# A change to a kernel

A Trainium2 kernel in raw Bass. Each change is traced through the code before it is run; then its result is given, and at the end why.

## The inputs

From the reference program:

~~~python
kernel_name = 'mk_xattn_ffn_d1_seqx_r4_953d0d'
~~~

The reference program's inputs, by name, type and shape:

~~~text
x: float32 [16, 256, 256]
fside_BxSxS_0: float32 [16, 256, 256]
ctx_1024: float32 [16, 256, 256]
L0_xattn_Wq: float32 [256, 256]
L0_xattn_bq: float32 [256]
L0_xattn_Wk: float32 [256, 256]
L0_xattn_bk: float32 [256]
L0_xattn_Wv: float32 [256, 256]
L0_xattn_bv: float32 [256]
L0_xattn_Wp: float32 [256, 256]
L0_xattn_bp: float32 [256]
L0_ffn_w_router: float32 [256, 8]
L0_ffn_w_gating: float32 [256, 8]
L0_ffn_w_gate: float32 [8, 256, 1024]
L0_ffn_w_up: float32 [8, 256, 1024]
L0_ffn_w_down: float32 [8, 1024, 256]
~~~

## The kernel

This version passes the check below. Parts that the changes do not touch are left out, as marked.

~~~python
from contextlib import ExitStack
import concourse.bass as bass
from concourse import mybir
ALU = mybir.AluOpType
ACT = mybir.ActivationFunctionType
AX = mybir.AxisListType
F32 = mybir.dt.float32
F32R = mybir.dt.float32r
F16 = mybir.dt.float16
BF16 = mybir.dt.bfloat16
P = 128
SLOTS = 4
# ... lines 13 to 15 left out
def kernel_body(nc, x, ctx1, ctx2, Wq, bq, Wk, bk, Wv, bv, Wp, bp, w_router, w_gating,
                              w_gate, w_up, w_down, out):
    B, N, D = x.shape
    E, _, F = w_gate.shape
    HD = 16
    H = D // HD
    QT = N // P
    KC = 4
# ... lines 24 to 30 stand in the diff
    HS = SLOTS * HD
    VW = 3 * HD + 1
    OCT = 8
    NOCT = STEPS // OCT
    DVE_LOW = (1, 3, 5, 7)
    SCALE = float(HD) ** -0.5
    T = B * N
    assert (N, D, H, B) == (256, 256, 16, 16) and F == 1024 and E == 8
    GB = 4
# ... lines 40 to 57 left out
    with ExitStack() as ctx:
        def sem(name):
            return ctx.enter_context(nc.semaphore(name))
        def sb(name, shape, dt=F32):
            return ctx.enter_context(nc.sbuf_tensor(name, shape, dt))
# ... lines 63 to 70 left out
        Pt = [sb(f"Pt{i}", [P, 2 * N]) for i in range(RING)]
        Pt_lo = [sb(f"Pt_lo{i}", [P, 2 * N], F16) for i in range(RING)]
        ident = sb("ident", [P, P])
        zeros = sb("zeros", [P, 4, 16])
        ident_r = sb("ident_r", [P, P], F32R)
# ... lines 76 to 87 left out
        XN = sb("XN", [P, QT, D])
        C1 = sb("C1", [P, QT, D])
        xT_hi, xT_lo = sb("xT_hi", [P, DC, N], F32R), sb("xT_lo", [P, DC, N], F32R)
        cT_hi, cT_lo = sb("cT_hi", [P, DC, N], F32R), sb("cT_lo", [P, DC, N], F32R)
        QK = sb("QK", [P, QT, D])
# ... lines 93 to 101 stand in the diff
        negmax = sb("negmax", [P, 2, 4])
        avs = sb("avs", [P, OCT, HD])
        rsum = sb("rsum", [P, OCT])
        ATT = sb("ATT", [P, QT, D])
        zT_hi, zT_lo = sb("zT_hi", [P, DC, N], F32R), sb("zT_lo", [P, DC, N], F32R)
# ... lines 107 to 122 left out
        cwT = sb("cwT", [E, N])
        ps_s = [pb(f"ps_s{i}", [P, NK]) for i in range(2)]
        ps_t = [pb(f"ps_t{i}", [P, 2 * N]) for i in range(2)]
        ps_a = pb("ps_a", [P, 512])
        ps_o = pb("ps_o", [P, DC, N])
        ps_m = [pb(f"ps_m{i}", [P, 512]) for i in range(2)]
        ps_gu = [ps_s[1], ps_t[1]]
# ... lines 130 to 133 left out
        xh, xl = sb("xh", [P, DC, GB, N], F32R), sb("xl", [P, DC, GB, N], F32R)
        acc = sb("acc", [P, DC, GB, N])
        hf = [sb(f"hf{i}", [P, N]) for i in range(FC)]
        h_hi = [sb(f"h_hi{i}", [P, N], F32R) for i in range(FC)]
        h_lo = [sb(f"h_lo{i}", [P, N], F32R) for i in range(FC)]
        cwb = sb("cwb", [P, GB, N])
        wout = sb("wout", [P, DC, N])
        yt = [sb(f"yt{i}", [P, QT, D]) for i in range(GB - 1)] + [X]
        class Count:
            def __init__(self, name, per):
                self.sem, self.per = sem(name), per
        fw_in = [Count(f"fw_in{n}", 16 * UPT) for n in range(3)]
        wh_done = Count("wh_done", 3 * UPT); wl_done = Count("wl_done", 3 * UPT)
        xhl_in = [Count(f"xhl_in{k}", 32) for k in range(GB)]
        cwb_in = [Count(f"cwb_in{k}", 16 * EPT) for k in range(GB)]
        CHUNKS = FC * STEPS
        gu_ps = Count("gu_ps", CHUNKS); tanh_done = Count("tanh_done", CHUNKS); gate_done = Count("gate_done", CHUNKS)
        hf_done = Count("hf_done", CHUNKS); hh_done = Count("hh_done", CHUNKS); hl_done = Count("hl_done", CHUNKS)
        d_ps = Count("d_ps", CHUNKS)
        wout_done = Count("wout_done", STEPS)
        acc_done = Count("acc_done", STEPS)
        acc_zero = sem("acc_zero"); y_ps = sem("y_ps"); y_done = sem("y_done")
        x1t_in = [sem(f"x1t_in{k}") for k in range(GB)]; y_out = [sem(f"y_out{k}") for k in range(GB)]
        w_in = sem("w_in"); const_ready = sem("const_ready"); w_split = sem("w_split")
        x_in = Count("x_in", 16); c1_in = Count("c1_in", 16); c2_in = Count("c2_in", 16)
        xr_in = Count("xr_in", 16)
        x1_out = Count("x1_out", 16); x2_out = Count("x2_out", 32); cw_out = Count("cw_out", 16)
        st_done = Count("st_done", 2); mv_done = Count("mv_done", 5); ve_done = Count("ve_done", 1)
        rstd_done = Count("rstd_done", 1); xn_done = Count("xn_done", 2)
        xT_ps = Count("xT_ps", 1); xT_h = Count("xT_h", 1); xT_l = Count("xT_l", 1)
        cT_ps = Count("cT_ps", 1); cT_h = Count("cT_h", 1); cT_l = Count("cT_l", 1)
        q_ps = Count("q_ps", 1); q_done = Count("q_done", 1)
# ... lines 166 to 176 stand in the diff
        avs_done = Count("avs_done", 4); rsum_done = Count("rsum_done", 4); att_done = Count("att_done", 4)
        aT_ps = Count("aT_ps", 1); aT_h = Count("aT_h", 1); aT_l = Count("aT_l", 1)
        o_ps = Count("o_ps", 1); x1_done = Count("x1_done", 1)
        st2_done = Count("st2_done", 2); mv2_done = Count("mv2_done", 5); ve2_done = Count("ve2_done", 1)
        rstd2_done = Count("rstd2_done", 1); x2_done = Count("x2_done", 2)
        x2T_ps = Count("x2T_ps", 1); x2T_h = Count("x2T_h", 1); x2T_l = Count("x2T_l", 1)
        lg_ps = Count("lg_ps", 1); lgs_done = Count("lgs_done", 1); lmax_done = Count("lmax_done", 1); ldif_done = Count("ldif_done", 1)
        lexp_done = Count("lexp_done", 2); lsum_done = Count("lsum_done", 1)
        cprod_done = Count("cprod_done", 1); csum_done = Count("csum_done", 2)
# ... lines 186 to 192 stand in the diff
                self.b, self.fixed = b, isinstance(b, int)
                self.low = b if self.fixed else low
                self.ffn, self.attn, self.last = self.low >= LAG, attn, self.fixed and b == LAG + TURNS - 1
            def has(self, d):
                return self.attn and (not self.fixed or 0 <= self.b + d < B)
            def wait(self, eng, count, d, nth):
                off = d * count.per + nth
                if self.fixed:
                    if self.b * count.per + off > 0:
                        eng.wait_ge(count.sem, self.b * count.per + off)
                else:
                    assert self.low * count.per + off > 0
                    eng.wait_ge(count.sem, self.b * count.per + off)
            def wait_ffn(self, eng, count, nth):
                self.wait(eng, count, -LAG, nth)
            def at(self, d):
                return bass.ds(self.b + d, 1)
        def turns(eng, body, first_weights=None, before_ffn=None, group_end=None):
# ... lines 211 to 224 left out
                body(Turn(b))
            if group_end:
                group_end(LAG + 2 * GB, False)
            with eng.Fori(LAG + 3 * GB, LAG + 4 * GB - 1) as b:
                body(Turn(b, LAG + 3 * GB, attn=False))
# ... lines 230 to 248 stand in the diff
            n, name, _, d = misc(turn, step - 1)
            return (n, name) if name in ("q", "o") else (None, None)
        def one_bank(turn, banks, i):
            return banks[0] if turn.ffn else banks[i % 2]
        def octet_bank(turn, o):
            return ps_a[:] if turn.ffn or o % 2 else ps_o[:].rearrange("p c n -> p (c n)")
        def output_bank(k):
            return ps_m[0][:] if k % 2 else ps_o[:].rearrange("p c n -> p (c n)")
        def wait_read_out(eng, turn, count, d, i):
            turn.wait(eng, count, d, i if turn.ffn else i - 1)
        def bank(n):
# ... lines 260 to 276 stand in the diff
            i = step + ahead
            return (i // STEPS, i % STEPS)
        V_AT = ((3, 5, 0), (0, 14, 1), (1, 22, 1), (2, 30, 1))
        def v_source(o):
            return VF[:, :, o * 4 * HD:(o + 1) * 4 * HD].rearrange("p c (h d) -> p c h d", d=HD)
        def v_rest():
            return vres[:].rearrange("p c (h d) -> p c h d", d=HD)
        def v_part(o, s):
            return VS[:, :, 4 * o:4 * o + 4, s * HD:(s + 1) * HD]
        def by_dve(i):
            return i % OCT in DVE_LOW
        def low_parts(i, dve):
            return sum(by_dve(j) == dve for j in range(i))
        def slots(stack, t, a, b, step):
            return stack[:, t * H:(t + QT) * H, a:b:step, :]
        def heads_twice(flat):
            v = flat.rearrange("p t (h d) -> p (t h) d", d=HD)
            return v.unsqueeze(2).broadcast_to([P, QT * H, 2, HD])
        def heads(flat):
            return flat.rearrange("p t (h d) -> p (t h) d", d=HD)
# ... lines 297 to 301 left out
        def _(eng):
            for n, w in enumerate((Wq, Wk, Wv, Wp)):
# ... lines 304 to 306 left out
            for n, v in enumerate((bq, bk, bv, bp)):
                eng.dma_start(braw[:, n], v.rearrange("(o n) -> o n", o=1).broadcast_to([2, D])).then_inc(w_in, 16)
            def one(v, turn, d):
                return v[turn.at(d)].rearrange("o p t d -> p (o t) d")
            def body(turn):
                for step in range(STEPS):
# ... lines 313 to 322 left out
                    if step == 8 and turn.has(1):
                        turn.wait(eng, v_3, 0, NOCT)
                        eng.dma_start(VF[:, QT:KC, :], one(c2_v, turn, 1)).then_inc(c2_in.sem, 16)
                    if step == 16 and turn.has(-1):
                        turn.wait(eng, x1_done, -1, 1)
                        eng.dma_start(x1_v[:, bass.ds((turn.b - 1) * QT, QT), :], X1[:]).then_inc(x1_out.sem, 16)
                    if step == 24 and turn.has(-1):
                        cols = bass.ds((turn.b - 1) * N, N)
                        turn.wait(eng, x2T_h, -1, 1)
                        eng.dma_start(d_xh[:, :, cols], zT_hi[:].bitcast(F32)).then_inc(x2_out.sem, 16)
                        turn.wait(eng, x2T_l, -1, 1)
                        eng.dma_start(d_xl[:, :, cols], zT_lo[:].bitcast(F32)).then_inc(x2_out.sem, 16)
                    if step == 31 and turn.has(-1):
                        turn.wait(eng, cwT_done, -1, 1)
                        eng.dma_start(d_cw[:, bass.ds((turn.b - 1) * N, N)], cwT[:]).then_inc(cw_out.sem, 16)
                    if turn.ffn:
                        ffn_loads(turn, step)
            def load_weights(n, e, quarter):
                ff = slice(quarter * UF, (quarter + 1) * UF)
# ... lines 342 to 345 left out
            def load_tokens(k, group):
                cols = bass.ds(group * (GB * N) + k * N, N)
                eng.dma_start(xh[:, :, k, :].bitcast(F32), d_xh[:, :, cols]).then_inc(xhl_in[k].sem, 16)
                eng.dma_start(xl[:, :, k, :].bitcast(F32), d_xl[:, :, cols]).then_inc(xhl_in[k].sem, 16)
            def load_combine(k, group, e):
                eng.dma_start(cwb[:, k, :], d_cw[bass.ds(e, 1), bass.ds(group * (GB * N) + k * N, N)]
                              .broadcast_to([P, N])).then_inc(cwb_in[k].sem, 16)
# ... lines 353 to 405 left out
            for count in (x1_out, x2_out, cw_out):
                eng.wait_ge(count.sem, count.per * B)
        @block.tensor
        def _(pe):
# ... lines 410 to 412 left out
            def project(ps, col, width, a, t, w, bias=None):
                if bias is not None:
                    pe.matmul(ps[:, col:col + width], minus_one[:], brow[:, bias].rearrange("p b n -> p (b n)"),
# ... lines 416 to 418 left out
                for act, wt in passes(a, w):
                    for c in range(DC):
                        mm = pe.matmul(ps[:, col:col + width], act[:, c, t * P:(t + 1) * P], wt[:, c, :],
                                       start=(n == 0), stop=(n == last))
                        n += 1
                return mm
            def transpose_in(ps, src):
                for c in range(DC):
                    for t in range(QT):
                        mm = pe.transpose(ps[:, c * N + t * P:c * N + (t + 1) * P],
                                          src[:, t, c * P:(c + 1) * P], ident[:])
                return mm
            def stack_block(stack, t, pair):
                return stack[:, t * H + 2 * pair:t * H + 2 * pair + 2].rearrange("p h s d -> p (h s d)")
            def do_misc(turn, n, name, k, d):
                ps = bank(n)
                wait_bank(pe, turn, n)
                if name == "xT":
                    turn.wait(pe, xn_done, 1, QT)
                    transpose_in(ps, XN).then_inc(xT_ps.sem, 1)
                elif name == "cT":
                    turn.wait(pe, c1_in, 1, 16)
                    transpose_in(ps, C1).then_inc(cT_ps.sem, 1)
                elif name == "q":
                    turn.wait(pe, xT_h, 1, 1)
                    turn.wait(pe, xT_l, 1, 1)
                    project(ps, 0, D, (xT_hi, xT_lo), 0, (wq_hi, wq_lo), slice(0, 1))
                elif name == "kv":
                    turn.wait(pe, cT_h, 1, 1)
                    turn.wait(pe, cT_l, 1, 1)
                    project(ps, 0, 2 * D, (cT_hi, cT_lo), k, (wkv_hi, wkv_lo),
                            slice(1, 3)).then_inc(kv_ps.sem, 1)
                elif name == "kT":
                    if k == 0:
                        for count in (ks_h, ks_l, ms_h, ms_l):
                            turn.wait(pe, count, 1, 1)
                    for t in range(KC):
# ... lines 456 to 477 stand in the diff
                elif name == "o":
                    turn.wait(pe, aT_h, -1, 1)
                    turn.wait(pe, aT_l, -1, 1)
                    project(ps, 0, D, (zT_hi, zT_lo), 0, (wp_hi, wp_lo), slice(3, 4))
                elif name == "x2T":
                    turn.wait(pe, x2_done, -1, QT)
                    transpose_in(ps, XN).then_inc(x2T_ps.sem, 1)
                elif name == "lg":
                    turn.wait(pe, x2T_h, -1, 1)
                    turn.wait(pe, x2T_l, -1, 1)
                    for t in range(QT):
                        col = t * 4 * E
                        for c in range(DC):
                            pe.matmul(ps[:, col:col + 4 * E], zT_hi[:, c, t * P:(t + 1) * P],
                                      wr[:, c].rearrange("p s e -> p (s e)"), start=(c == 0), stop=False)
                        for c in range(DC):
                            mm = pe.matmul(ps[:, col:col + 2 * E], zT_lo[:, c, t * P:(t + 1) * P], wr[:, c, 0, :],
                                           start=False, stop=(c == DC - 1))
                    mm.then_inc(lg_ps.sem, 1)
                elif name == "cwT":
                    turn.wait(pe, cw_done, -1, 1)
                    for t in range(QT):
                        mm = pe.transpose(ps[0:E, t * P:(t + 1) * P], cw[:, t, :], ident[:])
                    mm.then_inc(cwT_ps.sem, 1)
            def finish_misc(n, name):
                a, w, bias, count = {"q": ((xT_hi, xT_lo), (wq_hi, wq_lo), slice(0, 1), q_ps),
                                     "o": ((zT_hi, zT_lo), (wp_hi, wp_lo), slice(3, 4), o_ps)}[name]
                project(bank(n), D, D, a, 1, w, bias).then_inc(count.sem, 1)
            def gate_up(k, w, q):
                ff = slice(q * P, (q + 1) * P)
                for col, name in ((0, "g"), (N, "u")):
                    n = 0
                    for tok, wt in passes((xh, xl), w[name]):
                        for c in range(DC):
                            mm = pe.matmul(ps_gu[q][:, col:col + N], wt[:, c, ff], tok[:, c, k, :],
                                           start=(n == 0), stop=(n == 3 * DC - 1))
                            n += 1
                mm.then_inc(gu_ps.sem, 1)
# ... lines 516 to 526 left out
            def down(turn, step, q):
# ... lines 528 to 533 left out
                for c in range(DC):
                    for n, (hid, wt) in enumerate(passes((h_hi[q], h_lo[q]), W[unit % 2]["d"])):
                        mm = pe.matmul(ps_o[:, c, :], wt[:, q, c * P:(c + 1) * P], hid[:],
                                       start=(q == 0 and c == 0 and n == 0),
                                       stop=(q == FC - 1 and c == DC - 1 and n == 2))
                mm.then_inc(d_ps.sem, 1)
            def before_ffn():
                pe.wait_ge(max_done.sem, LAG * STEPS + AHEAD)
                pe.wait_ge(exp_done.sem, LAG * STEPS)
                for count in (avs_done, rsum_done):
                    pe.wait_ge(count.sem, LAG * NOCT - 1)
# ... lines 545 to 548 left out
            def group_end(first, last):
                pe.wait_ge(wout_done.sem, (first - LAG) * STEPS + (GB * STEPS + 1))
                wait_bank(pe, Turn(first + GB, LAG + GB), 0)
                for k in range(GB):
# ... lines 553 to 555 left out
                    for t in range(QT):
                        for c in range(DC):
                            mm = pe.transpose(output_bank(k)[:, t * D + c * P:t * D + (c + 1) * P], acc[:, c, k, t * P:(t + 1) * P], ident[:])
                    mm.then_inc(y_ps, 1)
                pe.wait_ge(y_done, first - (LAG - GB))
            pe.wait_ge(const_ready, CONSTS)
            pe.wait_ge(w_split, W_PARTS)
            def body(turn):
                for step in range(STEPS):
# ... lines 565 to 569 left out
                    n, name = second_half(turn, step)
                    if name:
                        finish_misc(n, name)
                    d, i = item_at(step, AHEAD)
                    if turn.has(d):
# ... lines 575 to 585 stand in the diff
                        down(turn, step, 1)
# ... lines 587 to 604 stand in the diff
                            mm = pe.matmul(a, Pt_lo[slot][:, col:col + P], VS[:, kc, h, :],
                                           start=False, stop=(kc == KC - 1))
# ... lines 607 to 622 stand in the diff
            def tanh_of(q):
                act.activation(hf[q][:], ps_gu[q][:, 0:N], ACT.Tanh, scale=0.5).then_inc(tanh_done.sem, 1)
            def high_of(q):
                act.activation(h_hi[q][:], hf[q][:], ACT.Copy).then_inc(hh_done.sem, 1)
            def weights_high(w, n):
                act.activation(w["gud"[n]][0][:], raw_weights(n), ACT.Copy).then_inc(wh_done.sem, 1)
# ... lines 629 to 654 left out
            def body(turn):
                for step in range(STEPS):
                    tanh_ahead(turn, step, 0)
                    n, name, k, d = misc(turn, step)
                    ps = bank(n) if name else None
                    if name in ("xT", "cT", "aT", "x2T"):
                        d, full, hi, out_c, used = {
                            "xT": (1, xT_ps, xT_hi, xT_h, (q_ps, 1)),
                            "cT": (1, cT_ps, cT_hi, cT_h, (kv_ps, QT)),
                            "aT": (-1, aT_ps, zT_hi, aT_h, (o_ps, 1)),
                            "x2T": (-1, x2T_ps, zT_hi, x2T_h, (lg_ps, 1))}[name]
                        if name == "x2T":
# ... lines 667 to 669 left out
                        if name == "aT":
                            turn.wait(act, lg_ps, -2, 1)
                            turn.wait(act, x2_out, -2, 32)
                        act.activation(hi[:].rearrange("p c n -> p (c n)"), ps[:], ACT.Copy).then_inc(out_c.sem, 1)
                    if name == "kT":
# ... lines 675 to 714 stand in the diff
                            if o == 0:
                                turn.wait(act, v_done, d, QT)
                                turn.wait(act, c2_in, d, 16)
                            turn.wait(act, av_ps, d - 1, OCT * (o + 1))
                            act.activation(v_part(o, 0), v_source(o), ACT.Copy).then_inc(v_1.sem, 1)
                        if step == at + 1 and turn.has(d):
                            turn.wait(act, v_r, d, o + 1)
                            act.activation(v_part(o, 1), v_rest(), ACT.Copy).then_inc(v_2.sem, 1)
                    if step == 26 and turn.has(-1):
                        turn.wait(act, ldif_done, -1, 1)
                        turn.wait(act, cprod_done, -2, 1)
                        turn.wait(act, lsum_done, -2, 1)
                        for g, scale in enumerate((1.0, GATE_SCALE)):
                            act.activation(lexp[:, :, g, :], ldif[:, :, g, :], ACT.Exp,
                                           scale=scale).then_inc(lexp_done.sem, 1)
# ... lines 730 to 736 stand in the diff
                    high_ahead(turn, step, 1)
# ... lines 738 to 744 stand in the diff
        def _(dve):
            dve.wait_ge(w_in, 16 * 10)
            dve.tensor_copy(bhi[:], braw[:]).then_inc(w_split, 1)
            parts = [(wq_hi[:], wq_lo[:], wraw[:, 0]), (wkv_hi[:, :, 0:D], wkv_lo[:, :, 0:D], wraw[:, 1]),
                     (wkv_hi[:, :, D:2 * D], wkv_lo[:, :, D:2 * D], wraw[:, 2]),
                     (wp_hi[:], wp_lo[:], wraw[:, 3]), (wr[:, :, 0, :], wr[:, :, 1, :], rraw[:])]
            for hi, _, raw in parts:
                dve.tensor_copy(hi, raw).then_inc(w_split, 1)
            for n, (hi, lo, raw) in enumerate(parts):
                dve.wait_ge(w_split, 2 + n)
                dve.tensor_tensor(lo, raw, hi.bitcast(F32), ALU.subtract).then_inc(w_split, 1)
            dve.wait_ge(const_ready, 8)
# ... lines 757 to 763 stand in the diff
                dve.scalar_tensor_tensor(out=hf[q][:], in0=hf[q][:], scalar=1.0, in1=ps_gu[q][:, 0:N],
                                         op0=ALU.add, op1=ALU.mult).then_inc(gate_done.sem, 1)
            def hidden_of(q):
                dve.tensor_tensor(hf[q][:], hf[q][:], ps_gu[q][:, N:2 * N], ALU.mult).then_inc(hf_done.sem, 1)
            def low_of(q):
                dve.tensor_tensor(h_lo[q][:], hf[q][:], h_hi[q][:].bitcast(F32), ALU.subtract).then_inc(hl_done.sem, 1)
            def ahead(turn, step, q, wait_for, work):
# ... lines 771 to 773 left out
            def weigh_output(turn, step):
                if turn.ffn:
# ... lines 776 to 779 left out
                    dve.scalar_tensor_tensor(out=wout[:], in0=ps_o[:], scalar=0.5,
                                             in1=cwb[:, k, :].unsqueeze(1).broadcast_to([P, DC, N]),
# ... lines 782 to 797 left out
            def norm_stats(turn, d, at, step, src, src_in, stt, m, v, st_c, mv_c, ve_c, rs_c):
                if step == at:
# ... lines 800 to 803 left out
                if step == at + 1:
# ... lines 805 to 807 left out
                if step == at + 2:
# ... lines 809 to 813 left out
                if step == at + 3:
# ... lines 815 to 844 left out
            def body(turn):
                for step in range(STEPS):
                    ahead(turn, step, 0, tanh_done, gate_of)
                    if turn.has(-1):
                        norm_stats(turn, -1, 15, step, X1, x1_done, st2, mv2, ve2, st2_done, mv2_done, ve2_done, rstd2_done)
# ... lines 850 to 853 left out
                    if turn.has(d) and i % OCT == OCT - 1:
                        o = i // OCT
                        a = octet_bank(turn, o)[:, 0:OCT * VW].rearrange("p (i w) -> p i w", w=VW)
                        turn.wait(dve, av_ps, d, i + 1)
                        turn.wait(dve, att_done, d, o)
                        dve.tensor_reduce(avs[:], a[:, :, 0:3 * HD].rearrange("p i (s d) -> p i d s", d=HD),
                                          AX.X, ALU.add).then_inc(avs_done.sem, 1)
                        dve.reciprocal(rsum[:], a[:, :, 3 * HD]).then_inc(rsum_done.sem, 1)
                    d, i = item_at(step, -BEHIND - 2)
                    if turn.has(d) and i % OCT == OCT - 1:
# ... lines 864 to 868 left out
                        dve.tensor_tensor(
                            ATT[:, :, o * 4 * HD:(o + 1) * 4 * HD].rearrange("p t (h d) -> p h t d", d=HD),
                            avs[:].rearrange("p (h t) d -> p h t d", t=QT),
                            rsum[:].rearrange("p (h t) -> p h t", t=QT).unsqueeze(3).broadcast_to([P, OCT // QT, QT, HD]),
                            ALU.mult).then_inc(att_done.sem, 1)
                    ahead(turn, step, 0, gate_done, hidden_of)
                    d, i = item_at(step, AHEAD)
                    if turn.has(d):
                        turn.wait(dve, s_ps, d, i + 1)
                        if i % 4 == 0:
                            turn.wait(dve, mq_l, d, i // 4 - 1)
                        dve.tensor_reduce(negmax[:, (i // 4) % 2, i % 4:i % 4 + 1], one_bank(turn, ps_s, i)[:], AX.X, ALU.max,
                                          negate=True).then_inc(max_done.sem, 1)
                    ahead(turn, step, 1, tanh_done, gate_of)
                    d, i = item_at(step, -1)
                    if turn.has(d) and by_dve(i):
                        turn.wait(dve, exp_done, d, i + 1)
                        slot = i % RING
                        dve.tensor_tensor(Pt_lo[slot][:], Pt[slot][:], Pt[slot][:].bitcast(BF16)[:, 1::2],
                                          ALU.subtract).then_inc(lo_dve.sem, 1)
                    ahead(turn, step, 1, gate_done, hidden_of)
                    ahead(turn, step, 0, hh_done, low_of)
                    n, name, k, d = misc(turn, step)
                    ps = bank(n) if name else None
                    if name in ("xT", "cT", "aT", "x2T"):
                        d, hi, lo, hi_c, lo_c, used = {
                            "xT": (1, xT_hi, xT_lo, xT_h, xT_l, (q_ps, 1)),
                            "cT": (1, cT_hi, cT_lo, cT_h, cT_l, (kv_ps, QT)),
                            "aT": (-1, zT_hi, zT_lo, aT_h, aT_l, (o_ps, 1)),
                            "x2T": (-1, zT_hi, zT_lo, x2T_h, x2T_l, (lg_ps, 1))}[name]
                        turn.wait(dve, hi_c, d, 1)
                        turn.wait(dve, used[0], d - 1, used[1])
                        dve.tensor_tensor(lo[:].rearrange("p c n -> p (c n)"), ps[:],
# ... lines 902 to 904 left out
                    if name2 == "o":
                        turn.wait(dve, o_ps, -1, 1)
                        turn.wait(dve, xr_in, -1, 16)
                        dve.tensor_tensor(X1[:], bank(n2)[:].rearrange("p (t n) -> p t n", n=D), X1[:],
                                          ALU.add).then_inc(x1_done.sem, 1)
# ... lines 910 to 916 left out
                    if name == "lg":
                        parts = ps[:, 0:QT * 4 * E].rearrange("p (t s e) -> p t s e", t=QT, s=2)
                        lg = lgs[:].rearrange("p t (g e) -> p t g e", g=2)
# ... lines 920 to 922 left out
                        dve.tensor_reduce(lmax[:], lg, AX.X, ALU.max).then_inc(lmax_done.sem, 1)
                        turn.wait(dve, lmax_done, -1, 1)
                        turn.wait(dve, lexp_done, -2, 2)
                        dve.tensor_tensor(ldif[:], lg, lmax[:].unsqueeze(3).broadcast_to([P, QT, 2, E]),
                                          ALU.subtract).then_inc(ldif_done.sem, 1)
# ... lines 928 to 934 left out
                    ahead(turn, step, 1, hh_done, low_of)
            turns(dve, body, None, before_ffn, group_end)
        @block.gpsimd
        def _(pool):
            pool.memset(ident[:], 0.0).then_inc(const_ready, 1)
            pool.memset(neg_half[:], -0.5).then_inc(const_ready, 1)
# ... lines 941 to 948 stand in the diff
            def take_off(turn, d, o, s, src, part_done, res, res_done):
                turn.wait(pool, part_done, d, o + 1)
                pool.tensor_tensor(res, src, v_part(o, s), ALU.subtract).then_inc(res_done.sem, 1)
            def weights_low(w, n):
# ... lines 953 to 965 left out
            def zero_acc(first, transposed):
                zero = zeros[:, 0:1, 0:1].broadcast_to([P, DC, N])
# ... lines 968 to 982 left out
            pool.wait_ge(const_ready, CONSTS)
            def body(turn):
                for step in range(STEPS):
                    d, i = item_at(step, AHEAD - 1)
                    if turn.has(d) and i % 4 == 3:
                        pair = i // 4
                        cols = mq[pair % 2][:].rearrange("p t (h r) -> p h t r", r=HS)
# ... lines 990 to 1000 stand in the diff
                        turn.wait(pool, x2_done, -2, QT)
                        pool.tensor_tensor(rstd2[:], ve2[:], neg_half[:], ALU.pow).then_inc(rstd2_done.sem, 1)
                    if step == 26 and turn.has(2):
                        turn.wait(pool, ve_done, 2, 1)
# ... lines 1005 to 1007 left out
                    if turn.has(d) and not by_dve(i):
                        turn.wait(pool, exp_done, d, i + 1)
                        slot = i % RING
                        pool.tensor_tensor(Pt_lo[slot][:], Pt[slot][:], Pt[slot][:].bitcast(BF16)[:, 1::2],
                                           ALU.subtract).then_inc(lo_pool.sem, 1)
                    for o, at, d in V_AT:
                        if step == at and turn.has(d):
                            turn.wait(pool, v_3, d, o)
# ... lines 1016 to 1024 stand in the diff
                        turn.wait(pool, ks_h, 1, 1)
                        pool.tensor_tensor(slots(kstack, 0, 1, 2, 1)[:, :, 0, :], heads(QK[:]),
                                           slots(kstack, 0, 0, 1, 1)[:, :, 0, :].bitcast(F32),
                                           ALU.subtract).then_inc(ks_l.sem, 1)
                    if step == 13 and turn.has(1):
                        turn.wait(pool, ms_h, 1, 1)
                        pool.tensor_tensor(slots(kstack, QT, 1, 2, 1)[:, :, 0, :], heads(VF[:, QT:KC, :]),
                                           slots(kstack, QT, 0, 1, 1)[:, :, 0, :].bitcast(F32),
# ... lines 1033 to 1040 left out
def kernel(**inputs):
# ... lines 1042 to 1051 left out
    for i, (shape, dtype) in enumerate(_OUTS):
# ... lines 1053 to 1058 left out
~~~

## The check

Each version is built for the chip and then run in the instruction-level simulator with its race detector on. The run must end, and the outputs must be finite and agree with the reference within bounds. A version can fail by a data race, a semaphore race, a deadlock, NaN or inf, wrong values, a read of memory that it has not written, or a refusal by the build. The simulator fills memory that was never written with NaN and refuses most reads of bytes that still belong to an earlier tile.

## Change 1, to the kernel above

~~~diff
--- before.py
+++ after.py
@@ -24,7 +24,8 @@
     NK = KC * P
     DC = D // P
     STEPS = H * QT
-    AHEAD = 12
+    AHEAD = 8
+    QRING = 4
     BEHIND = 5
     RING = 8
     PAIRS = H // 2
@@ -93,9 +94,8 @@
         VF = sb("VF", [P, KC, D])
         qstack = sb("qstack", [P, QT * H, SLOTS, HD], F32R)
         kstack = sb("kstack", [P, KC * H, SLOTS, HD], F32R)
-        QTs = sb("QTs", [P, PAIRS, N], F32R)
+        QTs = sb("QTs", [P, QRING, 2, N], F32R)
         mq = [sb(f"mq{i}", [P, QT, P], F32R) for i in range(2)]
-        QMs = [sb(f"QMs{i}", [P, N], F32R) for i in range(2)]
         KTs = sb("KTs", [P, PAIRS, NK], F32R)
         VS = sb("VS", [P, KC, H, VW], BF16)
         vres = sb("vres", [P, KC, 4 * HD])
@@ -166,11 +166,11 @@
         kv_ps = Count("kv_ps", 2); k_done = Count("k_done", 2); v_done = Count("v_done", 2)
         qs_h = Count("qs_h", 1); qs_l = Count("qs_l", 1)
         ks_h = Count("ks_h", 1); ks_l = Count("ks_l", 1); ms_h = Count("ms_h", 1); ms_l = Count("ms_l", 1)
-        qT_ps = Count("qT_ps", 4); qT_done = Count("qT_done", 4)
+        qT_ps = Count("qT_ps", 8); qT_done = Count("qT_done", 16)
         kT_ps = Count("kT_ps", 8); kT_done = Count("kT_done", 8)
         v_1 = Count("v_1", 4); v_r = Count("v_r", 4); v_2 = Count("v_2", 4); v_3 = Count("v_3", 4)
         s_ps = Count("s_ps", 32); max_done = Count("max_done", 32)
-        mq_h = Count("mq_h", 8); mq_l = Count("mq_l", 8); qm_ps = Count("qm_ps", 8); qm_done = Count("qm_done", 8)
+        mq_h = Count("mq_h", 8); mq_l = Count("mq_l", 8); qm_ps = Count("qm_ps", 8); qm_done = Count("qm_done", 16)
         t_ps = Count("t_ps", 32); exp_done = Count("exp_done", 32)
         lo_dve = Count("lo_dve", STEPS // OCT * len(DVE_LOW)); lo_pool = Count("lo_pool", STEPS - lo_dve.per)
         av_ps = Count("av_ps", 32)
@@ -186,7 +186,7 @@
         cden_done = Count("cden_done", 1); crec_done = Count("crec_done", 1); cw_done = Count("cw_done", 1)
         cwT_ps = Count("cwT_ps", 1); cwT_done = Count("cwT_done", 1)
         LOOP_FROM = 2
-        CONSTS = 12
+        CONSTS = 13
         W_PARTS = 12
         class Turn:
             def __init__(self, b, low=None, attn=True):
@@ -230,19 +230,24 @@
             body(Turn(LAG + 4 * GB - 1, attn=False))
             if group_end:
                 group_end(LAG + 3 * GB, True)
-        MISC = [(0, "qm", 1, 0, qm_done, 2), (1, "xT", 0, 1, xT_l, 1), (2, "kT", 7, 0, kT_done, 8),
-                (3, "cT", 0, 1, cT_l, 1), (4, "qm", 2, 0, qm_done, 3), (5, "qT", 3, 0, qT_done, 4),
-                (6, "q", 0, 1, q_done, 1), (8, "qm", 3, 0, qm_done, 4), (9, "aT", 0, -1, aT_l, 1),
-                (10, "kv", 0, 1, v_done, 1), (11, "kv", 1, 1, v_done, 2), (12, "qm", 4, 0, qm_done, 5),
-                (13, "o", 0, -1, x1_done, 1), (15, "qT", 0, 1, qT_done, 1), (16, "qm", 5, 0, qm_done, 6),
-                (17, "kT", 0, 1, kT_done, 1), (18, "kT", 1, 1, kT_done, 2), (19, "kT", 2, 1, kT_done, 3),
-                (20, "qm", 6, 0, qm_done, 7), (21, "kT", 3, 1, kT_done, 4), (22, "qT", 1, 1, qT_done, 2),
-                (23, "x2T", 0, -1, x2T_l, 1), (24, "qm", 7, 0, qm_done, 8), (25, "lg", 0, -1, ldif_done, 1),
-                (26, "kT", 4, 1, kT_done, 5), (27, "qT", 2, 1, qT_done, 3), (28, "qm", 0, 1, qm_done, 1),
-                (29, "kT", 5, 1, kT_done, 6), (30, "kT", 6, 1, kT_done, 7), (31, "cwT", 0, -1, cwT_done, 1)]
+        MISC = [(0, "kT", 5, 0), (1, "kT", 6, 0), (2, "qq", 1, 0), (3, "cT", 0, 1), (4, "kT", 7, 0), (6, "qq", 2, 0),
+                (8, "aT", 0, -1), (9, "kv", 0, 1), (10, "qq", 3, 0), (11, "kv", 1, 1), (12, "o", 0, -1),
+                (14, "qq", 4, 0), (15, "xT", 0, 1), (16, "q", 0, 1), (18, "qq", 5, 0), (19, "kT", 0, 1),
+                (20, "kT", 1, 1), (21, "kT", 2, 1), (22, "qq", 6, 0), (23, "x2T", 0, -1), (24, "kT", 3, 1),
+                (25, "lg", 0, -1), (26, "qq", 7, 0), (27, "kT", 4, 1), (30, "qq", 0, 1), (31, "cwT", 0, -1)]
+        def q_ahead(k, d):
+            return (k + 2) % PAIRS, d + (k + 2) // PAIRS
+        def released(name, k, d):
+            if name == "qq":
+                ahead, da = q_ahead(k, d)
+                return [(d, qm_done, 2 * k + 2), (da, qT_done, 2 * ahead + 2)]
+            count, nth = {"kT": (kT_done, k + 1), "kv": (v_done, k + 1), "xT": (xT_l, 1), "cT": (cT_l, 1), "aT": (aT_l, 1),
+                          "x2T": (x2T_l, 1), "q": (q_done, 1), "o": (x1_done, 1), "lg": (ldif_done, 1),
+                          "cwT": (cwT_done, 1)}[name]
+            return [(d, count, nth)]
         def misc(turn, step):
-            for n, (s, name, k, d, _, _) in enumerate(MISC):
-                if s == step and turn.has(d):
+            for n, (s, name, k, d) in enumerate(MISC):
+                if s == step and any(turn.has(at) for at, _, _ in released(name, k, d)):
                     return n, name, k, d
             return None, None, None, None
         def second_half(turn, step):
@@ -260,17 +265,12 @@
             return ps_m[n % 2]
         def wait_bank(eng, turn, n):
             m = n - 2
-            while m >= 0:
-                _, _, _, d, count, nth = MISC[m]
-                if turn.has(d):
-                    turn.wait(eng, count, d, nth)
-                    return
-                m -= 2
-            m += len(MISC)
-            while m >= 0:
-                _, _, _, d, count, nth = MISC[m]
-                if turn.has(d - 1):
-                    turn.wait(eng, count, d - 1, nth)
+            while m >= -len(MISC):
+                freed = [(d - (m < 0), count, nth) for d, count, nth in released(*MISC[m % len(MISC)][1:])]
+                for d, count, nth in freed:
+                    if turn.has(d):
+                        turn.wait(eng, count, d, nth)
+                if any(turn.has(d) for d, _, _ in freed):
                     return
                 m -= 2
         def item_at(step, ahead):
@@ -456,22 +456,21 @@
                         mm = pe.transpose(ps[:, t * P:(t + 1) * P].bitcast(F32R), stack_block(kstack, t, k),
                                           ident_r[:])
                     mm.then_inc(kT_ps.sem, 1)
-                elif name == "qm":
-                    pe.matmul(ps[:, 0:N], ident_r[:], QTs[:, k, :], start=True, stop=False)
-                    turn.wait(pe, mq_l, d, k + 1)
-                    for t in range(QT):
-                        mm = pe.matmul(ps[:, t * P:(t + 1) * P], mq[k % 2][:, t, :], ident_r[:],
-                                       start=False, stop=(t == QT - 1))
-                    mm.then_inc(qm_ps.sem, 1)
-                elif name == "qT":
-                    if k == 0:
-                        turn.wait(pe, qs_h, 1, 1)
-                        turn.wait(pe, qs_l, 1, 1)
-                    for pr in range(2):
+                elif name == "qq":
+                    if turn.has(d):
+                        turn.wait(pe, mq_l, d, k + 1)
                         for t in range(QT):
-                            mm = pe.transpose(ps[:, pr * N + t * P:pr * N + (t + 1) * P].bitcast(F32R),
-                                              stack_block(qstack, t, 2 * k + pr), ident_r[:])
-                    mm.then_inc(qT_ps.sem, 1)
+                            mm = pe.transpose(ps[:, t * P:(t + 1) * P].bitcast(F32R), mq[k % 2][:, t, :], ident_r[:])
+                        mm.then_inc(qm_ps.sem, 1)
+                    pair, da = q_ahead(k, d)
+                    if turn.has(da):
+                        if pair == 0:
+                            turn.wait(pe, qs_h, da, 1)
+                            turn.wait(pe, qs_l, da, 1)
+                        for t in range(QT):
+                            mm = pe.transpose(ps[:, N + t * P:N + (t + 1) * P].bitcast(F32R),
+                                              stack_block(qstack, t, pair), ident_r[:])
+                        mm.then_inc(qT_ps.sem, 1)
                 elif name == "aT":
                     turn.wait(pe, att_done, -1, NOCT)
                     transpose_in(ps, ATT).then_inc(aT_ps.sem, 1)
@@ -575,11 +574,10 @@
                         h, qt = i // QT, i % QT
                         if i % 4 == 0:
                             turn.wait(pe, kT_done, d, h // 2 + 1)
-                            turn.wait(pe, qT_done, d, h // 4 + 1)
+                            turn.wait(pe, qT_done, d, 2 * (h // 2) + 2)
                         wait_read_out(pe, turn, max_done, d, i)
-                        r = slice(HS * (h % 2), HS * (h % 2) + HS)
-                        pe.matmul(one_bank(turn, ps_s, i)[:], QTs[r, h // 2, qt * P:(qt + 1) * P], KTs[r, h // 2, :],
-                                  start=True, stop=True).then_inc(s_ps.sem, 1)
+                        pe.matmul(one_bank(turn, ps_s, i)[:], QTs[:, h // 2 % QRING, h % 2, qt * P:(qt + 1) * P],
+                                  KTs[:, h // 2, :], start=True, stop=True).then_inc(s_ps.sem, 1)
                     if turn.ffn:
                         gate_up_ahead(turn, step, 1)
                         down(turn, step, 0)
@@ -587,18 +585,17 @@
                     d, i = item_at(step, -BEHIND)
                     if turn.has(d):
                         h, qt, o = i // QT, i % QT, i // OCT
-                        if qt == 0:
-                            if by_dve(i) or by_dve(i + 1):
-                                turn.wait(pe, lo_dve, d, low_parts(i + 2, True))
-                            turn.wait(pe, lo_pool, d, low_parts(i + 2, False))
+                        if i % 4 == 0:
+                            turn.wait(pe, lo_dve, d, low_parts(i + 4, True))
+                            turn.wait(pe, lo_pool, d, low_parts(i + 4, False))
                         if i % OCT == 0:
                             turn.wait(pe, v_3, d, o + 1)
                             for count in (avs_done, rsum_done):
                                 turn.wait(pe, count, d, o if turn.ffn else o - 1)
                         a = octet_bank(turn, o)[:, (i % OCT) * VW:(i % OCT + 1) * VW]
                         for kc in range(KC):
-                            slot = (2 * h + kc // 2) % RING
-                            col = (kc % 2) * N + qt * P
+                            slot = (i // 4 * KC + kc) % RING
+                            col = (h % 2) * N + qt * P
                             hi = Pt[slot][:].bitcast(BF16)
                             pe.matmul(a, hi[:, 2 * col + 1:2 * (col + P):2], VS[:, kc, h, :],
                                       start=(kc == 0), stop=False)
@@ -607,16 +604,13 @@
                         mm.then_inc(av_ps.sem, 1)
                     if turn.has(0):
                         i = step
-                        h, half = i // 2, i % 2
-                        if i % 4 == 0:
-                            turn.wait(pe, qm_done, 0, h // 2 + 1)
+                        pair, kc = i // KC, i % KC
+                        if kc == 0:
+                            turn.wait(pe, qm_done, 0, 2 * pair + 2)
                         wait_read_out(pe, turn, exp_done, 0, i)
-                        r = slice(HS * (h % 2), HS * (h % 2) + HS)
-                        for c in range(2):
-                            kc = 2 * half + c
-                            mm = pe.matmul(one_bank(turn, ps_t, i)[:, c * N:(c + 1) * N], KTs[r, h // 2, kc * P:(kc + 1) * P],
-                                           QMs[(h // 2) % 2][r, :], start=True, stop=True)
-                        mm.then_inc(t_ps.sem, 1)
+                        pe.matmul(one_bank(turn, ps_t, i)[:], KTs[:, pair, kc * P:(kc + 1) * P],
+                                  QTs[:, pair % QRING].rearrange("p h n -> p (h n)"),
+                                  start=True, stop=True).then_inc(t_ps.sem, 1)
             turns(pe, body, None, before_ffn, group_end)
         @block.scalar
         def _(act):
@@ -675,40 +669,45 @@
                         turn.wait(act, kT_ps, d, k + 1)
                         turn.wait(act, t_ps, d - 1, 4 * k + 4)
                         act.activation(KTs[:, k, :], ps[:], ACT.Copy).then_inc(kT_done.sem, 1)
-                    if name == "qm":
-                        turn.wait(act, qm_ps, d, k + 1)
-                        turn.wait(act, t_ps, d, 4 * k - 4)
-                        act.activation(QMs[k % 2][:], ps[:, 0:N], ACT.Copy).then_inc(qm_done.sem, 1)
+                    if name == "qq":
+                        pair, da = q_ahead(k, d)
+                        if turn.has(da):
+                            turn.wait(act, qT_ps, da, pair + 1)
+                        if turn.has(d):
+                            turn.wait(act, qm_ps, d, k + 1)
+                            for h in range(2):
+                                top = slice(HS * h + 2 * HD, HS * h + 2 * HD + 2)
+                                act.activation(QTs[top, k % QRING, h, :], ps[top, 0:N], ACT.Copy).then_inc(qm_done.sem, 1)
+                        if turn.has(da):
+                            turn.wait(act, t_ps, da, KC * (pair - QRING + 1))
+                            for h in range(2):
+                                r = slice(HS * h, HS * h + HS)
+                                act.activation(QTs[r, pair % QRING, h, :], ps[r, N:2 * N], ACT.Copy).then_inc(qT_done.sem, 1)
                     if name == "kv":
                         turn.wait(act, kv_ps, 1, k + 1)
                         if k == 0:
-                            turn.wait(act, qs_l, 1, 1)
+                            turn.wait(act, qs_l, 0, 1)
                             turn.wait(act, v_3, 0, NOCT)
                         act.activation(QK[:, k, :], ps[:, 0:D], ACT.Copy).then_inc(k_done.sem, 1)
                         act.activation(VF[:, k, :], ps[:, D:2 * D], ACT.Copy).then_inc(v_done.sem, 1)
-                    if name == "qT":
-                        turn.wait(act, qT_ps, d, k + 1)
-                        turn.wait(act, qm_ps, d - 1, 2 * k + 2)
-                        act.activation(QTs[:, 2 * k:2 * k + 2, :].rearrange("p r n -> p (r n)"), ps[:],
-                                       ACT.Copy).then_inc(qT_done.sem, 1)
                     if name == "cwT":
                         turn.wait(act, cwT_ps, -1, 1)
                         turn.wait(act, cw_out, -2, 16)
                         act.activation(cwT[:], ps[0:E, 0:N], ACT.Copy).then_inc(cwT_done.sem, 1)
                     weights_ahead(turn, step)
                     tanh_ahead(turn, step, 1)
-                    if step == 8 and turn.has(1):
+                    if step == 19 and turn.has(1):
                         turn.wait(act, q_done, 1, 1)
-                        turn.wait(act, qT_ps, 0, PAIRS // 2)
+                        turn.wait(act, qT_ps, 0, PAIRS)
                         act.activation(slots(qstack, 0, 0, 2, 1), heads_twice(QK[:]), ACT.Copy).then_inc(qs_h.sem, 1)
                     if step == 12 and turn.has(1):
                         turn.wait(act, k_done, 1, QT)
                         turn.wait(act, kT_ps, 0, PAIRS)
-                        act.activation(slots(kstack, 0, 0, 3, 2), heads_twice(QK[:]), ACT.Copy).then_inc(ks_h.sem, 1)
+                        act.activation(slots(kstack, 0, 0, 4, 3), heads_twice(QK[:]), ACT.Copy).then_inc(ks_h.sem, 1)
                     if step == 13 and turn.has(1):
                         turn.wait(act, c2_in, 1, 16)
                         turn.wait(act, kT_ps, 0, PAIRS)
-                        act.activation(slots(kstack, QT, 0, 3, 2), heads_twice(VF[:, QT:KC, :]),
+                        act.activation(slots(kstack, QT, 0, 4, 3), heads_twice(VF[:, QT:KC, :]),
                                        ACT.Copy).then_inc(ms_h.sem, 1)
                     for o, at, d in V_AT:
                         if step == at and turn.has(d):
@@ -730,7 +729,7 @@
                     n, name = second_half(turn, step)
                     if name == "q":
                         turn.wait(act, q_ps, 1, 1)
-                        turn.wait(act, ks_l, 0, 1)
+                        turn.wait(act, ks_l, 1, 1)
                         act.activation(QK[:].rearrange("p t n -> p (t n)"), bank(n)[:], ACT.Copy,
                                        scale=SCALE).then_inc(q_done.sem, 1)
                     high_ahead(turn, step, 0)
@@ -738,7 +737,7 @@
                     if turn.has(0):
                         i = step
                         turn.wait(act, t_ps, 0, i + 1)
-                        turn.wait(act, av_ps, 0, (i - RING) // 2 * 2 + 2)
+                        turn.wait(act, av_ps, 0, KC * (i // KC) - RING + KC)
                         act.activation(Pt[i % RING][:], one_bank(turn, ps_t, i)[:], ACT.Exp).then_inc(exp_done.sem, 1)
             turns(act, body, first_weights, before_ffn)
         @block.vector
@@ -757,7 +756,8 @@
             dve.scalar_tensor_tensor(out=brow[:], in0=bhi[:].bitcast(F32), scalar=ident[0:2, 1:2], in1=braw[:],
                                      op0=ALU.mult, op1=ALU.subtract).then_inc(w_split, 1)
             dve.tensor_copy(ident_r[:], ident[:]).then_inc(const_ready, 1)
-            dve.memset(qstack[:, :, 3, :].bitcast(F32), 0.0).then_inc(const_ready, 1)
+            dve.memset(qstack[:, :, 2, :].bitcast(F32), 0.0).then_inc(const_ready, 1)
+            dve.memset(QTs[:].bitcast(F32), 0.0).then_inc(const_ready, 1)
             for m in mq:
                 dve.memset(m[:].bitcast(F32), 0.0).then_inc(const_ready, 1)
             def gate_of(q):
@@ -941,8 +941,8 @@
             pool.memset(zeros[:], 0.0).then_inc(const_ready, 1)
             pool.memset(minus_one[:].bitcast(F32), -1.0).then_inc(const_ready, 1)
             pool.memset(VS[:, :, :, 3 * HD:VW], 1.0).then_inc(const_ready, 1)
-            pool.memset(kstack[:, :, 3, 2:HD].bitcast(F32), 0.0).then_inc(const_ready, 1)
-            pool.memset(kstack[:, :, 3, 0:2].bitcast(F32), 1.0).then_inc(const_ready, 1)
+            pool.memset(kstack[:, :, 2, 2:HD].bitcast(F32), 0.0).then_inc(const_ready, 1)
+            pool.memset(kstack[:, :, 2, 0:2].bitcast(F32), 1.0).then_inc(const_ready, 1)
             pool.wait_ge(const_ready, 1)
             pool.affine_select(out=ident[:], in_=ident[:], compare_op=ALU.not_equal, fill=1.0, base=0,
                                pattern=[[-1, P]], channel_multiplier=1).then_inc(const_ready, 1)
@@ -990,11 +990,11 @@
                         nm = negmax[:, pair % 2, :].rearrange("p (h t) -> p h t", t=QT)
                         turn.wait(pool, max_done, d, i + 1)
                         turn.wait(pool, qm_ps, d, pair - 1)
-                        pool.tensor_tensor(cols[:, :, :, 3 * HD], nm,
+                        pool.tensor_tensor(cols[:, :, :, 2 * HD], nm,
                                            zeros[:, 0, 0:4].rearrange("p (h t) -> p h t", t=QT),
                                            ALU.add).then_inc(mq_h.sem, 1)
                         turn.wait(pool, mq_h, d, pair + 1)
-                        pool.tensor_tensor(cols[:, :, :, 3 * HD + 1], nm, cols[:, :, :, 3 * HD].bitcast(F32),
+                        pool.tensor_tensor(cols[:, :, :, 2 * HD + 1], nm, cols[:, :, :, 2 * HD].bitcast(F32),
                                            ALU.subtract).then_inc(mq_l.sem, 1)
                     if step == 18 and turn.has(-1):
                         turn.wait(pool, ve2_done, -1, 1)
@@ -1016,9 +1016,9 @@
                             take_off(turn, d, o, 0, v_source(o), v_1, v_rest(), v_r)
                         if step == at + 1 and turn.has(d):
                             take_off(turn, d, o, 1, v_rest(), v_2, v_part(o, 2), v_3)
-                    if step == 9 and turn.has(1):
+                    if step == 20 and turn.has(1):
                         turn.wait(pool, qs_h, 1, 1)
-                        pool.tensor_tensor(slots(qstack, 0, 2, 3, 1)[:, :, 0, :], heads(QK[:]),
+                        pool.tensor_tensor(slots(qstack, 0, 3, 4, 1)[:, :, 0, :], heads(QK[:]),
                                            slots(qstack, 0, 0, 1, 1)[:, :, 0, :].bitcast(F32),
                                            ALU.subtract).then_inc(qs_l.sem, 1)
                     if step == 12 and turn.has(1):
~~~

### Trace

1. Hunks in order.
   - AHEAD becomes 8 and QRING 4 appears. QTs becomes `[P, QRING, 2, N]` and QMs goes.
   - qT_done counts 16, qT_ps 8, qm_done 16.
   - CONSTS becomes 13.
   - MISC has 26 entries with `released` and `q_ahead`; `wait_bank` is rewritten.
   - PE: `qq` replaces `qm` and `qT`. Score, AV and transposed-score matmuls use full 128-row operands and new Pt indices.
   - ACT: `qq` copies, changed kv, qs and q waits, changed ks slots, and a new exp wait.
   - DVE memsets qstack slot 2 and QTs. Pool moves the ones to kstack slot 2, the maxima to rows 2*HD and 2*HD+1, and q low to slot 3 at step 20.

2. Algebra of the slots. q has slots 0,1 = high, 2 = zero, 3 = low. k has 0,3 = high (`0, 4, 3`), 1 = low, 2 = ones in two columns. The products are hi·hi, hi·lo, max·1 and lo·hi. With HS = 64, the max rows are 32,33 and 96,97. `top` gives 32:34 and 96:98, and Pool's columns `2 * HD`, `2 * HD + 1` land there after the transpose. The correct terms survive.

3. Are the other head's 64 rows of `QTs[:, slot, h]` defined? `dve.memset(QTs[:].bitcast(F32), 0.0)` writes all of them, and later writes to plane h touch only head h's rows. Const count: Pool's ident, neg_half, zeros, minus_one, VS, two kstack memsets and affine_select make 8; DVE's ident_r, qstack, QTs and two mq make 5. The total is 13. PE waits CONSTS, and ACT's writes follow qT_ps from PE, so the memset is ordered before both.

4. Schedule of qT. Score item 4p runs at step 4p-8 (pair 0 at 24 and pair 1 at 28 of the previous turn). qq6 (22) supplies pair 0, qq7 (26) pair 1, qq0 (30) pair 2, qq1 (2) pair 3 for step 4, and qq5 (18) pair 7 for step 20. Each precedes its reader. The wait `2 * (h // 2) + 2` equals two increments per pair, in pair order.

5. Schedule of qm. Score items of pair k end at step 4k-5, Pool builds mq at 4k-4, qq k runs at 4k-2, and transposed scores start at 4k. Pair 0 is built at 28 with qq0 at 30, pair 7 at 24 with qq7 at 26. PE's `qm_done` wait 2*pair+2 matches. Pool's reuse wait `qm_ps, pair - 1` covers pair-2 in mq. No cycle appears.

6. Ring of QTs. Pair p overwrites p-4 and waits t_ps KC*(p-3). For pair 0 of the next turn that is 32-12 = 20, the end of pair 4; for pair 2, 28, the end of pair 6; for pair 3, zero in its own turn, the end of the previous pair 7. Score reads of the old pair preceded its maxima, hence its t. The `top` write after the score read is ordered by max_done → mq_l → qm_ps, and its WAW with the earlier row copy by qT_done → scores → the same chain. The incoming rows also reset 32,33 to zero, since qstack slot 2 is zero.

7. PSUM within qq: could ACT read columns 0:N while PE writes N:2N in the same bank? ACT waits qT_ps before qm_ps whenever both halves exist, so both writes are finished. The next PE user waits on both entries of `released`. Length 26 keeps parity across the turn: n=0 looks at index 24 (qq0), freed at d=0 by qm_done 2 and qT_done 6. At b=-1 qq6 has only the qT half, and at b=15 only the qm half; each engine tests the same `has`. Legality: ACT partition starts are 0, 64 for 64 rows and 32, 96 for 2 rows, inside quadrants, and PSUM reads are allowed.

8. Pt. t item i = 4·pair+kc fills `Pt[i % 8]` with both heads. AV item 4p runs at step 4p+5; the low part of 4p+3 is made at step 4p+4. The waits `low_parts(i + 4, ...)` cover all four slots, both engines, and through them exp. Columns `(h % 2) * N + qt * P` match `p (h n)`. Exp of pair p needs av_ps 4p-4: AV item 4p-5 is issued at step 4p, ahead of that step's t. For p=0 the value is 32b-4, freeing the previous pair 6 in slots 0-3. This holds without a cycle.

9. QK reuse. kv at step 9 waits qs_l of the present turn, made at step 20 of the previous one. q at step 17 waits ks_l of turn+1, made at Pool step 12. qs_h at 19 waits q_done and qT_ps through pair 7 (qq5 at 18). qq6 at 22 waits qs_h and qs_l. The removed `qm_ps, d - 1` wait protected the old QTs and is replaced by t_ps.

10. KTs: kT0..4 at 19, 20, 21, 24, 27 and kT5..7 at 0, 1, 4, each ahead of its scores (24, 28, 0, 4, 8, 12, 16, 20). The overwrite waits t_ps of the previous turn, 4k+4. kstack's rewrite at step 12 waits kT_ps 8, reached at step 4.

11. V: kv0 at step 9 waits v_3 of octet 3, done at step 6. aT at 8 follows the last att_done at step 6. o at 12/13 precedes the X1 statistics at 15.

12. xT moves from step 1 to 15, after `o`. XN is shared with x2, whose rstd2 comes at step 18, so the x2 write falls later in the order. Whether DVE waits on xT_ps there, rather than leaning on the old PE order through o_ps, lies in left-out lines. Nothing printed shows it missing.

13. Start of FFN: `before_ffn` waits max_done LAG*32 + AHEAD, now 8, matching the 8 items issued ahead with two banks. Space: QTs keeps 8 KiB per partition, and QMs frees 2 KiB.

14. Forecast: no fault follows from the printed code. The riskiest new access is the overwrite of a QTs ring slot, closed by `turn.wait(act, t_ps, da, KC * (pair - QRING + 1))`. The residual doubt is XN after the move of xT, which would be a race. A pass is expected.

Verdict before the run: it passes the check (chance of passing: 80 in 100).

### Result

The version passed the check. It also gave the right result on a Trainium2 chip.

## Why change 1 passed

A near version failed with a data race:

~~~text
PsumBankConflict: PSUM bank conflict (core 0): Activation READ(ps_m0) and the earlier PE WRITE(ps_m0) both use PSUM bank 6, partitions 32-63, and nothing orders them: the earlier instruction is PE instruction #70 and engine Activation is only synchronized with PE instructions through #68.
Prior Instruction I-1572 :  PE Matmult out=[dt.float32r@ps_m0_set+384:[[512, 128], [1, 128]]] in=[dt.float32r@ident_r_set:[[128, 128], [1, 128]], dt.float32r@qstack_set+1280:[[2048, 128], [1, 128]]] start_tensor_calc=True stop_tensor_calc=True is_transpose=True tile_size=(128, 128) tile_position=(0, 0)  update:S[qT_ps]++1
[cut]
~~~

From that version to this one:

~~~diff
--- before.py
+++ after.py
@@ -671,4 +671,7 @@
                         act.activation(KTs[:, k, :], ps[:], ACT.Copy).then_inc(kT_done.sem, 1)
                     if name == "qq":
+                        pair, da = q_ahead(k, d)
+                        if turn.has(da):
+                            turn.wait(act, qT_ps, da, pair + 1)
                         if turn.has(d):
                             turn.wait(act, qm_ps, d, k + 1)
@@ -676,7 +679,5 @@
                                 top = slice(HS * h + 2 * HD, HS * h + 2 * HD + 2)
                                 act.activation(QTs[top, k % QRING, h, :], ps[top, 0:N], ACT.Copy).then_inc(qm_done.sem, 1)
-                        pair, da = q_ahead(k, d)
                         if turn.has(da):
-                            turn.wait(act, qT_ps, da, pair + 1)
                             turn.wait(act, t_ps, da, KC * (pair - QRING + 1))
                             for h in range(2):
~~~

The place most easily broken is the `qq` bank. PE puts two results in one bank: the `mq` transposes into columns 0:N, counted by `qm_ps`, then the `qstack` transposes into N:2N, counted by `qT_ps`. The Trainium skill's page on PSUM says two engines collide by bank and 32-partition quadrant, disjoint columns included. So ACT may read columns 0:N only once the second half is written too.

`turn.wait(act, qT_ps, da, pair + 1)` now stands before the `top` copies. The near version had it after them, so only `qm_ps` guarded the read of `ps[top, 0:N]`. Its message fits: the prior write is at `ps_m0_set+384`, which is N + 128, from `qstack_set+1280`. That is t = 1 of pair 2, which `qq` 0 carries, and its MISC index 24 gives `ps_m0`. Partitions 32-63 hold `top` of h = 0. ACT was synchronized through PE #68, likely the last `mq` transpose, while the write was #70.

Afterwards `wait_bank` waits for both entries of `released`, so the next PE user cannot overwrite a half still being read. Where `turn.has(da)` is false, PE writes no second half.

The trace in hindsight. The forecast was right. Step 7 decided it: it asked whether ACT could read 0:N while PE writes N:2N, and closed that with the `qT_ps` wait ahead of `qm_ps`, the very order the near version lacked. One slip there: "inside quadrants" does not hold for the 64-row copies; 0:64 and 64:128 each cover two quadrants, while the 2-row slices at 32 and 96 stay within one. The recounted numbers hold: 13 constants, 26 MISC entries, `t_ps` offsets -12, -4 and 0, Pt slots, 8 KiB for `QTs`. Step 14 ranked the `QTs` ring above this bank. Step 12 rested on left-out lines for XN; the clean run with the race detector shows no race there. Step 8's item 4p+3 is odd, hence DVE's, and its offset is printed as `item_at(step, -1)`; only Pool's offset for the even items lies in a left-out line, and the step names none.

To carry over. When a change packs two PE results with separate semaphores into the same 32-partition quadrants of one PSUM bank, and PE writes the second without waiting for the read of the first, check that the reading engine is ordered after both writes before its first read, even of the first result's columns, and that the bank's next writer is ordered after both reads.
